# A change to a kernel

A Trainium2 kernel in Tile for eight cores. Each change is traced through the code before it is run; then its result is given, and at the end why.

## The inputs

From the reference program:

~~~python
kernel_name = 'mk_conv_preact_d1_conv_nchw256_54c41c'
~~~

The reference program's inputs, by name, type and shape, before any split over the cores:

~~~text
x: bfloat16 [64, 256, 28, 28]
L0_conv_M: bfloat16 [256, 256, 3, 3]
L0_conv_Z: bfloat16 [8, 256, 256, 3, 3]
L0_conv_alpha: bfloat16 [256, 1, 1]
L0_conv_rv: bfloat16 [1, 8]
~~~

## The kernel

This version passes the check below.

~~~python
import numpy as np
from concourse import mybir
from concourse.libnrt import PhysicalAddress, logical_to_physical_core_id
from concourse.replica_groups import get_dma_mask_from_physical
CORES = ("core_a", "core_b", "hbm")
BF = mybir.dt.bfloat16
F32 = mybir.dt.float32
F16 = mybir.dt.float16
ALU = mybir.AluOpType
ACT = mybir.ActivationFunctionType
AX = mybir.AxisListType
GROUPS = [list(range(8))]
SLOTS = 12
GROUP, LAG = 6, 3
ROUNDS = 32
CREDITS = -(-(ROUNDS - SLOTS) // GROUP)
Q = 392
NI = 8
HW = 784
T = 14
W = 28
ORDER = (0, 3, 1, 2)
def input_shard_spec():
    return {
        "x": (CORES, None, None, None),
        "L0_conv_M": (CORES, None, None, None),
        "L0_conv_Z": (None, CORES, None, None, None),
    }
def _tables():
    p = np.arange(128)[:, None]
    c = np.zeros((128, 169), np.float32)
    c[:, :128] = np.where(p // 8 == np.arange(128) // 8, -1.0, 0.0)
    c[:, 128:160] = p % 32 == np.arange(32)
    c[:, 160:168] = p // 32 == np.arange(8) % 3
    c[64:96, 168] = 1.0
    return c
def kernel(tc, ins, outs):
    nc = tc.nc
    x, M, Z = ins["x"], ins["L0_conv_M"], ins["L0_conv_Z"]
    alpha, rv = ins["L0_conv_alpha"], ins["L0_conv_rv"]
    out = outs[0]
    tab_d = nc.inline_tensor(_tables(), name="tables")
    from contextlib import ExitStack
    with ExitStack() as st:
        const = st.enter_context(tc.sbuf_pool(name="const", bufs=1))
        upool = st.enter_context(tc.sbuf_pool(name="u", bufs=3))
        rpool = st.enter_context(tc.sbuf_pool(name="r", bufs=2))
        tmp = st.enter_context(tc.sbuf_pool(name="tmp", bufs=2))
        opool = st.enter_context(tc.sbuf_pool(name="o", bufs=3))
        psum = st.enter_context(tc.psum_pool(name="ps", bufs=4))
        zt = [const.tile([96, 3, 1152], BF, name=f"zt{ic}") for ic in range(2)]
        xt = [const.tile([128, 2, HW], BF, name=f"x{i}") for i in range(NI)]
        tab = const.tile([128, 169], F32, name="tab")
        neg = const.tile([128, 128], BF, name="neg")
        rvb = const.tile([96, 8], BF, name="rvb")
        pk = const.tile([96, 9], F32, name="pk")
        coef = const.tile([96, 3], F32, name="coef")
        rsel = const.tile([96, 3, 32], BF, name="rsel")
        al_b = const.tile([128, 2], BF, name="al_b")
        al = const.tile([128, 2], F32, name="al")
        zero = const.tile([128, 512], BF, name="zero")
        gate = const.tile([1, 2], BF, name="gate")
        sg0 = const.tile([128, 1], BF, name="sg0")
        g1 = const.tile([128, 32, 6], BF, name="g1")
        gsum = const.tile([128, 32, 6], BF, name="gsum")
        wmine = [const.tile([128, 32, 6], BF, name=f"wm{q}") for q in range(4)]
        wall = [const.tile([128, 256, 6], BF, name=f"wall{q}") for q in range(4)]
        slots = [const.tile([128, 7, Q], BF, name=f"slot{k}")
                 for k in range(SLOTS)]
        zf = Z.rearrange("k o i a b -> (k o) (i a b)")
        mf = M.rearrange("o i a b -> o (i a b)")
        def load_x(eng, i):
            eng.dma_start(xt[i][:], x[i].rearrange("(h p) a b -> p h (a b)", p=128))
        st.enter_context(tc.manual_schedule())
        nc.vector.memset(zero[:], 0.0)
        nc.scalar.dma_start(tab[:], tab_d[:])
        for ic in range(2):
            cols = slice(ic * 1152, ic * 1152 + 1152)
            nc.sync.dma_start(zt[ic][:, 0:2, :], zf[0:192, cols].rearrange("(g p) f -> p g f", p=96))
            if ic == 0:
                nc.sync.dma_start(rvb[:], rv[0:1, :].to_broadcast([96, 8]))
            nc.sync.dma_start(zt[ic][0:64, 2, :], zf[192:256, cols])
            nc.sync.dma_start(zt[ic][64:96, 2, :], mf[:, cols])
        for i in range(3):
            load_x(nc.sync, i)
        with nc.allow_non_contiguous_dma(reason="two values per partition"):
            nc.gpsimd.dma_start(al_b[:], alpha.rearrange("(h p) a b -> p (h a b)", p=128))
        cc = st.enter_context(tc.collective(
            replica_groups=GROUPS, shared_outs=[w[:] for w in wall] + [s[:] for s in slots],
            sems=4 + ROUNDS + CREDITS))
        nc.scalar.activation(sg0[:], zero[:, 0:1], ACT.Sign)
        warm = psum.tile([128, 512], F32, name="warm", tag="A")
        for k in range(9):
            nc.tensor.matmul(warm[:], zero[:, 0:128], zero[:], start=True, stop=True)
        nc.vector.tensor_copy(pk[:, 8:9], tab[0:96, 168:169])
        nc.vector.tensor_tensor(pk[:, 0:8], rvb[:], tab[0:96, 160:168], op=ALU.mult)
        nc.vector.tensor_reduce(coef[:], pk[:].rearrange("p (g b) -> p g b", b=3), axis=AX.X, op=ALU.add)
        nc.vector.tensor_tensor(rsel[:], tab[0:96, 128:160].unsqueeze(1).to_broadcast([96, 3, 32]),
                                coef[:].unsqueeze(2).to_broadcast([96, 3, 32]), op=ALU.mult)
        nc.vector.tensor_copy(neg[:], tab[:, 0:128])
        for ic in range(2):
            wps = psum.tile([128, 512], F32, name="wps", tag="B")
            for tap in range(9):
                for g in range(3):
                    nc.tensor.matmul(
                        wps[:, tap * 32:tap * 32 + 32],
                        zt[ic][:, g, tap::9],
                        rsel[:, g, :],
                        start=(g == 0), stop=(g == 2),
                    )
            for ky, dst in ((0, wmine[0]), (2, wmine[3]), (1, g1)):
                nc.scalar.activation(
                    dst[:, :, 3 * ic:3 * ic + 3].rearrange("p j k -> p k j"),
                    wps[:, 96 * ky:96 * ky + 96].rearrange("p (k j) -> p k j", j=32), ACT.Sign)
        def gather(q):
            inc = cc.remote_dma_broadcast_einops(
                wall[q][:].rearrange("p (r j) c -> p r (j c)", r=8),
                wmine[q][:].rearrange("p j c -> p (j c)"),
                remote_sem=cc.sems[q], repeat="R p f -> S p R f")
            cc.wait_inc(cc.sems[q], inc, acquire=[wall[q][:]])
        gather(0)
        gather(3)
        def sums_on_pe(i):
            mps = psum.tile([128, 2, 112], F32, name="mps", tag="A")
            for ic in range(2):
                for c in range(7):
                    nc.tensor.matmul(mps[:, ic, :], neg[:], xt[i][:, ic, c * 112:c * 112 + 112],
                                     start=(c == 0), stop=(c == 6))
            return mps
        def reduced(mps):
            nsum = tmp.tile([128, 2], F32, name="nsum")
            nc.vector.tensor_reduce(nsum[:], mps[:], axis=AX.X, op=ALU.add)
            return nsum
        def sums_on_act(i, ic, part):
            junk = rpool.tile([128, HW], BF, name="junk", tag="junk")
            nc.scalar.activation(junk[:], xt[i][:, ic, :], ACT.Copy, accum_out=part[:, ic:ic + 1])
        def signs(i, r, nsum, ic, rows=slice(0, 28)):
            px = slice(W * rows.start, W * rows.stop)
            nc.scalar.activation(r[:, ic, px], xt[i][:, ic, px], ACT.Sign,
                                 bias=nsum[:, ic:ic + 1], scale=float(8 * HW))
        def new_r():
            return rpool.tile([128, 2, HW], BF, name="r")
        def new_u():
            return upool.tile([128, 2, 4, T, W], BF, name="u")
        def transform(r, u, pos, c=slice(0, 2), t0=0, t1=T):
            rr = r[:].rearrange("p c (t e w) -> p c t e w", t=T, e=2)
            ev, od = rr[:, c, :, 0, :], rr[:, c, :, 1, :]
            if pos == 0:
                a = max(t0, 1)
                nc.vector.tensor_tensor(u[:, c, 0, a:t1], od[:, :, a - 1:t1 - 1], od[:, :, a:t1], op=ALU.subtract)
                if t0 == 0:
                    nc.vector.tensor_scalar(u[:, c, 0, 0], od[:, :, 0], -1.0, None, op0=ALU.mult)
            elif pos == 3:
                b = min(t1, T - 1)
                nc.vector.tensor_tensor(u[:, c, 3, t0:b], ev[:, :, t0 + 1:b + 1], ev[:, :, t0:b], op=ALU.subtract)
                if t1 == T:
                    nc.vector.tensor_scalar(u[:, c, 3, T - 1], ev[:, :, T - 1], -1.0, None, op0=ALU.mult)
            else:
                nc.vector.tensor_tensor(u[:, c, pos, t0:t1], od[:, :, t0:t1], ev[:, :, t0:t1],
                                        op=ALU.add if pos == 1 else ALU.subtract)
        spans = {1: (slice(0, W), slice(0, W)), 0: (slice(1, W), slice(0, W - 1)),
                 2: (slice(0, W - 1), slice(1, W))}
        def banks():
            return (psum.tile([128, 2, 256], F32, name="pa", tag="A"),
                    psum.tile([128, 2, 256], F32, name="pb", tag="B"))
        def conv(step, u, acc, order, part=None):
            i, oh, t0, m = step
            pa, pb = acc
            dst = {1: pa[:, 0], 2: pa[:, 1], 0: pb[:, 0], 3: pb[:, 1]}
            for k, pos in enumerate(order):
                if part is not None and k == len(order) - 1:
                    nc.tensor.matmul(pb[:, 0, 200:202], tab[:, 0:128], part[:], start=True, stop=True)
                out_rows = dst[pos][:, 0:m * W].rearrange("p (t w) -> p t w", t=m)
                n = 0
                for ic in range(2):
                    for kx in (1, 0, 2):
                        so, si = spans[kx]
                        nc.tensor.matmul(
                            out_rows[:, :, so],
                            wall[pos][:, 128 * oh:128 * oh + 128, ic * 3 + kx],
                            u[:, ic, pos, t0:t0 + m, si],
                            start=(n == 0), stop=(n == 5),
                        )
                        n += 1
        def nsum_of(acc):
            nsum = tmp.tile([128, 2], F32, name="nsum")
            nc.vector.tensor_copy(nsum[:], acc[1][:, 0, 200:202])
            return nsum
        def output(step, acc, quick):
            i, oh, t0, m = step
            pa, pb = acc
            f = m * W
            ot = opool.tile([128, Q], BF, name="ot")
            c12 = tmp.tile([128, 2, 196], F16, name="c12")
            nc.scalar.copy(c12[:, :, 0:f], pa[:, :, 0:f])
            sd = tmp.tile([128, 2, 196], F16, name="sd")
            nc.vector.tensor_tensor(sd[:, 0, 0:f], c12[:, 0, 0:f], c12[:, 1, 0:f], op=ALU.add)
            nc.vector.tensor_tensor(sd[:, 1, 0:f], c12[:, 0, 0:f], c12[:, 1, 0:f], op=ALU.subtract)
            t2 = tmp.tile([128, 7, 2, W], F32, name="t2")
            sd_rows = sd[:, :, 0:f].rearrange("p e (t w) -> p e t w", t=m)
            pb_rows = pb[:, :, 0:f].rearrange("p e (t w) -> p e t w", t=m)
            x_px = xt[i][:, oh, 2 * W * t0:2 * W * t0 + 2 * f]
            if quick:
                x_rows = x_px.rearrange("p (t e w) -> p e t w", t=m, e=2)
                ot_rows = ot[:, 0:2 * f].rearrange("p (t e w) -> p e t w", t=m, e=2)
                for k in range(2):
                    nc.vector.scalar_tensor_tensor(
                        t2[:, 0:m, k], sd_rows[:, k], al[:, oh:oh + 1], x_rows[:, k], op0=ALU.mult, op1=ALU.add)
                for k in range(2):
                    nc.vector.scalar_tensor_tensor(
                        ot_rows[:, k], pb_rows[:, k], al[:, oh:oh + 1], t2[:, 0:m, k], op0=ALU.mult, op1=ALU.add)
                return ot
            nc.vector.tensor_tensor(t2[:, 0:m].rearrange("p t e w -> p e t w"), pb_rows, sd_rows, op=ALU.add)
            nc.vector.scalar_tensor_tensor(
                ot[:, 0:2 * f], t2[:, 0:m].rearrange("p t e w -> p (t e w)"), al[:, oh:oh + 1],
                x_px, op0=ALU.mult, op1=ALU.add)
            return ot
        o5 = out.rearrange("(r i) (h p) a b -> i h p r (a b)", r=8, p=128)
        credits, rounds = [], []
        def deliver(step, ot):
            i, oh, t0, m = step
            n = len(rounds)
            rounds.append(None)
            slot = slots[n % SLOTS]
            f = 2 * W * m
            px = slice(2 * W * t0, 2 * W * t0 + f)
            g, first = divmod(n - SLOTS, GROUP)
            if g >= 0 and first == 0:
                cc.wait_inc(cc.sems[4 + ROUNDS + g], credits[g], block_collective=True)
            for arm in tc.SwitchCoreId([mybir.EngineType.Pool, mybir.EngineType.SP], n=256):
                rank = arm.logical % 8
                root = arm.logical - rank
                def phys(r):
                    return logical_to_physical_core_id(root + r, arm.node_id_4, trn_type="TRN2")
                mask = [get_dma_mask_from_physical(phys(r), phys(0)) for r in range(8)]
                if rank:
                    dpa = PhysicalAddress.from_phys(phys(0), node_id=arm.node_id_4)
                    cc.remote_dma(slot[:, rank - 1, 0:f], ot[:, 0:f], remote_sem=cc.sems[4 + n],
                                  pid=dpa.pnc, routing_id=dpa.rid, dma_engine_mask=mask[rank])
                    if 0 < n < 4:
                        nc.sync.dma_start(gate[:], ot[0:1, 0:2])
                        load_x(nc.sync, 4 + n)
                else:
                    if n == 0:
                        for k in range(5, NI):
                            load_x(nc.gpsimd, k)
                    nc.sync.dma_start(o5[i, oh, :, 0, px], ot[:, 0:f])
                    cc.wait_inc(cc.sems[4 + n], sum(bin(m).count("1") for m in mask[1:]), acquire=[slot[:]])
                    nc.sync.dma_start(o5[i, oh, :, 1:8, px], slot[:, :, 0:f])
            g, left = divmod(n - LAG - GROUP + 1, GROUP)
            if left == 0 and 0 <= g < CREDITS:
                free = [slots[k % SLOTS][:] for k in range(GROUP * g, GROUP * g + GROUP)]
                credit = cc.remote_sem_update_broadcast(cc.sems[4 + ROUNDS + g], release=free)
                credits.append(credit.ins.remote_sem_inc())
        steps = [(i, oh, t0, 7) for i in range(NI) for t0 in (0, 7) for oh in range(2)]
        acc, rs, us, parts, nsums = {}, {}, {}, {}, {}
        def start(s):
            acc[s] = banks()
            conv(steps[s], us[steps[s][0]], acc[s], (1, 2, 0, 3), parts.get(s))
        i_of = lambda s: steps[s][0]
        def finish(s):
            deliver(steps[s], output(steps[s], acc[s], i_of(s) == NI - 1))
        before, behind = {}, {}
        total_at = {}
        def at(table, s, *what):
            table.setdefault(s, []).append(what)
        for j in range(2, NI):
            b = 4 * j
            total_at[j] = max(b - 8, 2)
            for ic in range(2):
                at(before, max(b - 10 + ic, 1), "sum", j, ic)
                at(behind, max(b - 8 + ic, 2 + ic), "sign", j, ic)
            for k, pos in enumerate((1, 2, 0, 3)):
                at(behind, max(b - 5 + k, 3 + k), "u", j, pos)
        sums = {}
        def prepare(what, j, k):
            if what == "sum":
                if k == 0:
                    sums[j] = tmp.tile([128, 2], F32, name="part")
                sums_on_act(j, k, sums[j])
                if k == 1:
                    parts[total_at[j]] = sums[j]
            elif what == "sign":
                if k == 0:
                    rs[j] = new_r()
                signs(j, rs[j], nsums[j], k)
            else:
                if j not in us:
                    us[j] = new_u()
                transform(rs[j], us[j], k)
        m0, m1 = sums_on_pe(0), sums_on_pe(1)
        nc.vector.tensor_tensor(gsum[:], wmine[0][:], wmine[3][:], op=ALU.add)
        nc.vector.tensor_tensor(gsum[:], gsum[:], g1[:], op=ALU.add)
        nc.vector.tensor_scalar(wmine[1][:], gsum[:], 0.5, None, op0=ALU.mult)
        gather(1)
        n0 = reduced(m0)
        nc.vector.tensor_tensor(wmine[2][:], wmine[1][:], g1[:], op=ALU.subtract)
        gather(2)
        rs[0], us[0], rs[1], us[1] = new_r(), new_u(), new_r(), new_u()
        for ic in range(2):
            signs(0, rs[0], n0, ic, slice(0, 16))
            transform(rs[0], us[0], 0, slice(ic, ic + 1), 0, 7)
        for pos in (3, 1, 2):
            transform(rs[0], us[0], pos, t1=7)
        n1 = reduced(m1)
        for ic in range(2):
            signs(0, rs[0], n0, ic, slice(16, 28))
        for i in (3, 4):
            load_x(nc.scalar, i)
        nc.vector.tensor_copy(al[:], al_b[:])
        for ic in range(2):
            signs(1, rs[1], n1, ic)
        acc[0], acc[1] = banks(), banks()
        for s, order in ((0, (0, 3)), (1, (0, 3)), (0, (1, 2)), (1, (1, 2))):
            conv(steps[s], us[0], acc[s], order)
        for s in range(len(steps)):
            for one in before.get(s, ()):
                prepare(*one)
            if s == 0:
                for pos in ORDER:
                    transform(rs[0], us[0], pos, t0=7)
            if 1 < s + 1 < len(steps):
                start(s + 1)
            for j, at_step in total_at.items():
                if at_step == s:
                    nsums[j] = nsum_of(acc[s])
            finish(s)
            if s in (0, 1):
                for pos in (1, 2) if s == 0 else (0, 3):
                    transform(rs[1], us[1], pos)
            for one in behind.get(s, ()):
                prepare(*one)
~~~

## The check

Each version is built for the chip and then run in the instruction-level simulator with its race detector on. The run must end, and the outputs must be finite and agree with the reference within bounds. A version can fail by a data race, a semaphore race, a deadlock, NaN or inf, wrong values, a read of memory that it has not written, or a refusal by the build. The simulator fills memory that was never written with NaN and refuses most reads of bytes that still belong to an earlier tile. Tile gives a tile its slot at its first write; tiles of one tag take their slots in the order in which the code first writes them, while other ready work may be reordered; a deadlock over slots is found when the kernel is built.

## Change 1, to the kernel above

~~~diff
--- before.py
+++ after.py
@@ -14,12 +14,13 @@
 GROUP, LAG = 6, 3
 ROUNDS = 32
 CREDITS = -(-(ROUNDS - SLOTS) // GROUP)
-Q = 392
+Q = 448
 NI = 8
 HW = 784
 T = 14
 W = 28
 ORDER = (0, 3, 1, 2)
+BIG = 4
 def input_shard_spec():
     return {
         "x": (CORES, None, None, None),
@@ -46,6 +47,7 @@
         upool = st.enter_context(tc.sbuf_pool(name="u", bufs=3))
         rpool = st.enter_context(tc.sbuf_pool(name="r", bufs=2))
         tmp = st.enter_context(tc.sbuf_pool(name="tmp", bufs=2))
+        once = st.enter_context(tc.sbuf_pool(name="once", bufs=1))
         opool = st.enter_context(tc.sbuf_pool(name="o", bufs=3))
         psum = st.enter_context(tc.psum_pool(name="ps", bufs=4))
         zt = [const.tile([96, 3, 1152], BF, name=f"zt{ic}") for ic in range(2)]
@@ -65,6 +67,11 @@
         gsum = const.tile([128, 32, 6], BF, name="gsum")
         wmine = [const.tile([128, 32, 6], BF, name=f"wm{q}") for q in range(4)]
         wall = [const.tile([128, 256, 6], BF, name=f"wall{q}") for q in range(4)]
+        wbig = {p: const.tile([128, 256, 6], BF, name=f"wbig{p}") for p in (3, 4)}
+        wtmp = [const.tile([128, 256, 6], BF, name=f"wtmp{k}") for k in range(2)]
+        ubig = const.tile([128, 2, 6, 7, W], BF, name="ubig")
+        r4 = const.tile([128, 2, HW], BF, name="r4")
+        al24 = const.tile([128, 2], F32, name="al24")
         slots = [const.tile([128, 7, Q], BF, name=f"slot{k}")
                  for k in range(SLOTS)]
         zf = Z.rearrange("k o i a b -> (k o) (i a b)")
@@ -158,6 +165,38 @@
             else:
                 nc.vector.tensor_tensor(u[:, c, pos, t0:t1], od[:, :, t0:t1], ev[:, :, t0:t1],
                                         op=ALU.add if pos == 1 else ALU.subtract)
+        def big_weights():
+            g, e = wtmp
+            for h in range(2):
+                o = slice(128 * h, 128 * h + 128)
+                yield lambda o=o: nc.vector.tensor_scalar(e[:, o], wall[3][:, o], 4.0, None, op0=ALU.mult)
+                yield lambda o=o: nc.gpsimd.tensor_tensor(g[:, o], wall[1][:, o], wall[2][:, o], op=ALU.subtract)
+                yield lambda o=o: nc.gpsimd.tensor_tensor(e[:, o], e[:, o], wall[0][:, o], op=ALU.add)
+                yield lambda o=o: nc.vector.tensor_scalar(g[:, o], g[:, o], 2.0, None, op0=ALU.mult)
+                yield lambda o=o: nc.gpsimd.tensor_tensor(wbig[3][:, o], e[:, o], g[:, o], op=ALU.add)
+                yield lambda o=o: nc.gpsimd.tensor_tensor(wbig[4][:, o], e[:, o], g[:, o], op=ALU.subtract)
+        def big_rows(r):
+            def rows(v):
+                v = v[:].rearrange("p c (t e w) -> p c t e w", t=7, e=4)
+                return (v[:, :, :, e, :] for e in range(4))
+            d1, d2, d3, d4 = rows(r)
+            f1, f2, f3, f4 = rows(r4)
+            u = [ubig[:, :, p] for p in range(6)]
+            s12, s34, q12, q43, a, b, c, f, h = (const.tile([128, 2, 7, W], BF, name=f"big{k}")[:] for k in range(9))
+            def tt(o, x0, x1, op):
+                return lambda: nc.gpsimd.tensor_tensor(o, x0, x1, op=op)
+            def scale(o, x0, k):
+                return lambda: nc.vector.tensor_scalar(o, x0, k, None, op0=ALU.mult)
+            add, sub = ALU.add, ALU.subtract
+            return [
+                scale(r4[:], r[:], 4.0),
+                tt(s12, f1, f2, add), tt(s34, d3, d4, add), tt(u[1], s34, s12, sub),
+                tt(q12, f1, f2, sub), tt(q43, d4, d3, sub), tt(u[2], q12, q43, add),
+                tt(a, d4, d2, sub), tt(b, d3, d1, sub), scale(b, b, 2.0), tt(u[3], a, b, add), tt(u[4], a, b, sub),
+                scale(c[:, :, 0], f2[:, :, 0], -1.0), tt(c[:, :, 1:7], f4[:, :, 0:6], f2[:, :, 1:7], sub), tt(u[0], c, a, add),
+                scale(f[:, :, 6], d3[:, :, 6], -1.0), tt(f[:, :, 0:6], d1[:, :, 1:7], d3[:, :, 0:6], sub),
+                tt(h, f1, f3, sub), tt(u[5], f, h, add),
+            ]
         spans = {1: (slice(0, W), slice(0, W)), 0: (slice(1, W), slice(0, W - 1)),
                  2: (slice(0, W - 1), slice(1, W))}
         def banks():
@@ -165,8 +204,13 @@
                     psum.tile([128, 2, 256], F32, name="pb", tag="B"))
         def conv(step, u, acc, order, part=None):
             i, oh, t0, m = step
-            pa, pb = acc
+            pa, pb = acc[:2]
             dst = {1: pa[:, 0], 2: pa[:, 1], 0: pb[:, 0], 3: pb[:, 1]}
+            weights = wall
+            if i == BIG:
+                pc = acc[2]
+                dst = {1: pa[:, 0], 2: pa[:, 1], 3: pc[:, 0], 4: pc[:, 1], 0: pb[:, 0], 5: pb[:, 1]}
+                weights = {0: wall[0], 1: wall[1], 2: wall[2], 3: wbig[3], 4: wbig[4], 5: wall[3]}
             for k, pos in enumerate(order):
                 if part is not None and k == len(order) - 1:
                     nc.tensor.matmul(pb[:, 0, 200:202], tab[:, 0:128], part[:], start=True, stop=True)
@@ -177,7 +221,7 @@
                         so, si = spans[kx]
                         nc.tensor.matmul(
                             out_rows[:, :, so],
-                            wall[pos][:, 128 * oh:128 * oh + 128, ic * 3 + kx],
+                            weights[pos][:, 128 * oh:128 * oh + 128, ic * 3 + kx],
                             u[:, ic, pos, t0:t0 + m, si],
                             start=(n == 0), stop=(n == 5),
                         )
@@ -215,15 +259,41 @@
                 ot[:, 0:2 * f], t2[:, 0:m].rearrange("p t e w -> p (t e w)"), al[:, oh:oh + 1],
                 x_px, op0=ALU.mult, op1=ALU.add)
             return ot
+        def output_big(step, acc):
+            i, oh, _, _ = step
+            pa, pb, pc = acc
+            c = tmp.tile([128, 2, 2, 196], F32, name="cbig")
+            nc.scalar.mul(c[:, 0], pa[:, :, 0:196], -8.0)
+            nc.scalar.copy(c[:, 1], pc[:, :, 0:196])
+            S = once.tile([128, 2, 196], F32, name="sbig")
+            D = once.tile([128, 2, 196], F32, name="dbig")
+            nc.vector.tensor_tensor(D[:], c[:, :, 0], c[:, :, 1], op=ALU.subtract)
+            nc.vector.tensor_tensor(S[:], c[:, :, 0], c[:, :, 1], op=ALU.add)
+            y = once.tile([128, 7, 4, W], F32, name="ybig")
+            e = [y[:, :, k] for k in range(4)]
+            def rows(v):
+                return v.rearrange("p (t w) -> p t w", t=7)
+            def stt(o, x0, k, x1):
+                nc.vector.scalar_tensor_tensor(o, rows(x0), k, x1, op0=ALU.mult, op1=ALU.add)
+            stt(e[1], D[:, 1], 2.0, rows(D[:, 0]))
+            stt(e[2], S[:, 1], 4.0, rows(S[:, 0]))
+            stt(e[3], D[:, 1], 8.0, rows(D[:, 0]))
+            nc.vector.tensor_tensor(e[0], rows(S[:, 0]), rows(S[:, 1]), op=ALU.add)
+            stt(e[0], pb[:, 0, 0:196], 6.0, e[0])
+            stt(e[3], pb[:, 1, 0:196], 24.0, e[3])
+            for px in (slice(0, 448), slice(448, HW)):
+                ot = opool.tile([128, Q], BF, name="ot")
+                nc.vector.scalar_tensor_tensor(
+                    ot[:, 0:px.stop - px.start], y[:].rearrange("p t e w -> p (t e w)")[:, px], al24[:, oh:oh + 1],
+                    xt[i][:, oh, px], op0=ALU.mult, op1=ALU.add)
+                deliver(i, oh, px, ot)
         o5 = out.rearrange("(r i) (h p) a b -> i h p r (a b)", r=8, p=128)
         credits, rounds = [], []
-        def deliver(step, ot):
-            i, oh, t0, m = step
+        def deliver(i, oh, px, ot):
             n = len(rounds)
             rounds.append(None)
             slot = slots[n % SLOTS]
-            f = 2 * W * m
-            px = slice(2 * W * t0, 2 * W * t0 + f)
+            f = px.stop - px.start
             g, first = divmod(n - SLOTS, GROUP)
             if g >= 0 and first == 0:
                 cc.wait_inc(cc.sems[4 + ROUNDS + g], credits[g], block_collective=True)
@@ -252,27 +322,43 @@
                 free = [slots[k % SLOTS][:] for k in range(GROUP * g, GROUP * g + GROUP)]
                 credit = cc.remote_sem_update_broadcast(cc.sems[4 + ROUNDS + g], release=free)
                 credits.append(credit.ins.remote_sem_inc())
-        steps = [(i, oh, t0, 7) for i in range(NI) for t0 in (0, 7) for oh in range(2)]
+        steps = [(i, oh, t0, 7) for i in range(NI) for t0 in ((0,) if i == BIG else (0, 7)) for oh in range(2)]
+        first = [next(s for s in range(len(steps)) if steps[s][0] == i) for i in range(NI)]
         acc, rs, us, parts, nsums = {}, {}, {}, {}, {}
         def start(s):
             acc[s] = banks()
-            conv(steps[s], us[steps[s][0]], acc[s], (1, 2, 0, 3), parts.get(s))
+            if i_of(s) == BIG:
+                acc[s] += (psum.tile([128, 2, 256], F32, name="pc", tag="A"),)
+                conv(steps[s], ubig, acc[s], (1, 2, 3, 4, 0, 5), parts.get(s))
+            else:
+                conv(steps[s], us[i_of(s)], acc[s], (1, 2, 0, 3), parts.get(s))
         i_of = lambda s: steps[s][0]
         def finish(s):
-            deliver(steps[s], output(steps[s], acc[s], i_of(s) == NI - 1))
+            if i_of(s) == BIG:
+                output_big(steps[s], acc[s])
+                return
+            i, oh, t0, m = steps[s]
+            px = slice(2 * W * t0, 2 * W * (t0 + m))
+            deliver(i, oh, px, output(steps[s], acc[s], i == NI - 1))
         before, behind = {}, {}
         total_at = {}
         def at(table, s, *what):
             table.setdefault(s, []).append(what)
         for j in range(2, NI):
-            b = 4 * j
+            b = first[j]
             total_at[j] = max(b - 8, 2)
             for ic in range(2):
                 at(before, max(b - 10 + ic, 1), "sum", j, ic)
                 at(behind, max(b - 8 + ic, 2 + ic), "sign", j, ic)
+            if j == BIG:
+                for k in range(19):
+                    at(behind, b - 7 + k // 3, "rows", j, k)
+                for k in range(12):
+                    at(behind, 2 + k // 2, "weights", j, k)
+                continue
             for k, pos in enumerate((1, 2, 0, 3)):
                 at(behind, max(b - 5 + k, 3 + k), "u", j, pos)
-        sums = {}
+        sums, many = {}, {}
         def prepare(what, j, k):
             if what == "sum":
                 if k == 0:
@@ -284,6 +370,14 @@
                 if k == 0:
                     rs[j] = new_r()
                 signs(j, rs[j], nsums[j], k)
+            elif what == "weights":
+                if k == 0:
+                    many[what] = list(big_weights())
+                many[what][k]()
+            elif what == "rows":
+                if k == 0:
+                    many[what] = big_rows(rs[j])
+                many[what][k]()
             else:
                 if j not in us:
                     us[j] = new_u()
@@ -308,6 +402,7 @@
         for i in (3, 4):
             load_x(nc.scalar, i)
         nc.vector.tensor_copy(al[:], al_b[:])
+        nc.vector.tensor_scalar(al24[:], al[:], 1.0 / 24, None, op0=ALU.mult)
         for ic in range(2):
             signs(1, rs[1], n1, ic)
         acc[0], acc[1] = banks(), banks()
~~~

### Trace

1. Hunks in order, without judgement.
 - Constants: `Q` 392→448, `BIG = 4`.
 - New pool `once`, bufs=1.
 - New const tiles `wbig3/4`, `wtmp0/1`, `ubig`, `r4`, `al24`. `slots` grow with `Q`.
 - `big_weights` is a generator of 12 closures. `big_rows` is a list of closures over 9 further tiles `big0..8`.
 - `conv` takes a third bank `pc` and a `weights` map when `i == BIG`.
 - `output_big` uses `cbig` (tmp) and `sbig`, `dbig`, `ybig` (once), and makes two deliveries.
 - `deliver` now takes `(i, oh, px, ot)`.
 - `steps` and `first`: image 4 has two steps of seven 4-row tiles. `start` and `finish` branch on `BIG`.
 - The schedule tables get "rows" (19 entries) and "weights" (12 entries), and `prepare` gets their branches. `al24` is computed after `al`.

2. SBUF space, bytes per partition.
 - const: zt 13824, xt 25088, tab 676, neg 256, small tiles with rsel and zero about 1298, g1 and gsum 768, wmine 1536, wall 12288, wbig 6144, wtmp 6144, ubig 4704, r4 3136, al24 8, slots 12·7·448·2 = 75264, big0..8 9·784 = 7056. Sum 158190.
 - u: 3·6272 = 18816. r: 2·(3136+1568) = 9408.
 - tmp: 2·(8+8+784+784+1568+3136) = 12576. once: 1568+1568+3136 = 6272. o: 3·896 = 2688.
 - Total 207950. The Trainium skill's SBUF page gives about 208 KiB usable, 212992. About 5042 bytes remain, and rounding about a dozen small tiles to 32 bytes takes roughly 400. The sum fits, provided nothing unseen claims several KiB.

3. Do the rounds still number 32? The steps are 7·4+2 = 30, and image 4's two steps deliver twice each: 28+4 = 32 = `ROUNDS`. `f` is 448 or 336 there and 392 elsewhere, all within `Q`. The name `first` inside `deliver` is a local from `g, first = divmod(...)` and does not disturb the list. The credit arithmetic depends only on `n`, so the semaphore indices are unchanged.

4. PSUM slots. Tag A has 4 banks. `first` = [0, 4, 8, 12, 16, 18, 22, 26].
 - Loop 15: `start(16)` takes pa16 and pc16 beside pa15, so three are live; then `finish(15)`.
 - Loop 16: `start(17)` takes pa17 and pc17; pa15's readers were already issued, so four are live.
 - Loop 17: `start(18)` takes a bank of step 16, whose readers came in `finish(16)`.
 Every required release precedes its claimant in program order, so no slot cycle appears.

5. Bank contents in `conv`. For BIG, dst is 1→pa0, 2→pa1, 3→pc0, 4→pc1, 0→pb0, 5→pb1, each 196 fp32 at offset 0 or 256. Groups run one after another, each closed by its sixth matmul before the next opens. A later `first_mm` clears bits, not data, per the PSUM page, so finished groups keep their sums.

6. Operand legality.
 - `big_rows` and `big_weights` put only SBUF tiles on `nc.gpsimd`, which the PSUM rule permits.
 - `output_big` has one PSUM tensor per instruction: `pb[:, 0, 0:196]` with `e[0]` in SBUF, then pb[:, 1] with `e[3]`.
 - `c[:, :, 0]` is [128, 2, 196], matching `D` and `S`.
 The operands are legal.

7. Weights. Entries k = 0..11 fall at behind steps 2 + k//2, that is 2 to 7. They read `wall[0..3]`, already acquired by the gathers. Both halves of `wbig` are written by the end of loop 7, long before step 16.

8. Totals and signs for image 4. b = 16, `total_at[4]` = 8, sums before 6 and 7, so `parts[8]` exists when loop 7 calls `start(8)`. Signs come behind 8 and 9. Row entry k=0 is also behind 9, but the sign entry was appended first, so `scale(r4[:], r[:], 4.0)` follows both signs. Image 5 (b = 18): total 10, sums 8 and 9, u 13..16, and `start(18)` is in loop 17. Image 7: total 18, sums 16 and 17. These are in time.

9. Slots of `r`, bufs=2. rs[6] takes rs[4]'s slot with its sign at behind 14. The last readers of rs[4] are entries k=15 and 16, at 16−7+5 = 14, appended earlier for j=4. Entry k=17 reads only `r4`. The reuse is ordered.

10. Is every plane of `ubig` written before `start(16)` reads it? Count the list in `big_rows`:
 - 0 scale r4
 - 1 s12, 2 s34, 3 u[1]
 - 4 q12, 5 q43, 6 u[2]
 - 7 a, 8 b, 9 scale b, 10 u[3], 11 u[4]
 - 12 scale c, 13 c, 14 u[0]
 - 15 scale f, 16 f
 - 17 h, 18 u[5]
 That is 19 entries, matching `range(19)`. `at(behind, b - 7 + k // 3, ...)` places k=0..2 at 9, k=9..11 at 12, k=15..17 at 14, and k=18 at 16−7+6 = 15.

11. Run loop s=15 by hand. Its order is: `before[15]`; `start(s + 1)`, hence `start(16)`; `finish(15)`; then `behind[15]`. `start(16)` traces `conv(steps[16], ubig, acc[16], (1, 2, 3, 4, 0, 5), ...)`. Its last position reads `u[:, ic, pos, t0:t0 + m, si]` with pos=5, that is `ubig[:, :, 5]`. The only writer, `tt(u[5], f, h, add)`, is entry 18 in `behind[15]`, traced after those matmuls. By contrast the ordinary "u" entries end at b−5+3 = b−2, one iteration sooner.

12. Could dependency tracking or reordering rescue the read? A read traced before a write is a write-after-read edge: it makes GpSimd wait for the matmuls and does not make the matmuls wait for GpSimd. No other line touches plane 5; `ubig` has one const slot and no memset. So the six pos=5 matmuls of step 16 read bytes that nothing has written, which the simulator holds as NaN. `start(17)`, in loop 16, comes after entry 18 and reads good data. If the read were let through, pb[:, 1] of step 16 would carry NaN into `e[3]` and the second image-4 row of results.

13. Weighing. Space, rounds, banks, weights and the `r` slots hold. The certain fault, on every schedule, is the read of `ubig[:, :, 5]` by step 16 before its first write. It is ordered by the tracker, so it is not a race. The forecast is a read of never-written memory, met at those matmuls, with NaN as its visible symptom if it is reported only later.

Verdict before the run: it reads memory that it has not written, or goes out of bounds (chance of passing: 3 in 100).

### Result

The version read memory that it had not written, or went out of bounds.

~~~text
concourse.bass_interp.WorkerFailure: Worker process crashed during simulation: 2 (exit code 1), 3 (exit code 1), 4 (exit code 1), 5 (exit code 1), 6 (exit code 1), 7 (exit code 1), 8 (exit code 1)
Worker 2 raised RuntimeError: Attempt to read data for sbuf tensor ubig_150 (id: 41) accessed memory that's uninitialized
(The other workers' errors are in this exception's `raised`, and on stderr.)
~~~

## Trying a fix

Steps 10 and 11 found it: the uninitialized read of `ubig_150` is plane 5, written by entry 18 behind loop 15, after `start(16)`. A repair can place that entry behind loop 14. The "weights" and "u" tables end early enough and need no change.

~~~diff
--- before.py
+++ after.py
@@ -353,5 +353,5 @@
             if j == BIG:
                 for k in range(19):
-                    at(behind, b - 7 + k // 3, "rows", j, k)
+                    at(behind, b - 7 + min(k // 3, 5), "rows", j, k)
                 for k in range(12):
                     at(behind, 2 + k // 2, "weights", j, k)
~~~

Entries 15 to 18 now run in order behind loop 14, so `f`, `h` and plane 5 are all written before `start(16)`. The first row entry stays behind both signs, and no tile or semaphore is added, so space and counts are unchanged. The remaining risk is a fault that the early read hid, in `output_big` or its two deliveries; the transform coefficients and the factor 1/24 agree on paper, which makes a pass likely. Chance of passing: 86 in 100.

The patched version passed the check.

The run confirms that issuing entry 18 behind loop 14 removes the unwritten read, and that nothing else in the change fails the check; the patched version was not run on a chip. The patch cures the fault. It gives up a little of the spread: loop 14 now issues four row entries instead of three, and loop 15 issues none. Placing entry 18 in `before[15]`, which runs ahead of `start(16)`, should also mend it (not run).

## Why change 1 failed

Tile takes the direction of a dependency from the order in which the code issues the two accesses. A reader issued before the only writer of its bytes is tracked as write-after-read: the writer waits for the reader and not the reverse. The message names the tensor but no plane or instruction; the plane and the reading matmuls come from the code's issue order, and the patch that moves only entry 18 bears them out. Before the change, the last "u" entry of each image from 2 on was issued at least one loop ahead of the `start` that needed it.

A chip would be harmed too. The matmuls would take whatever SBUF held, and step 16's `pb[:, 1]` would feed wrong numbers into `e[3]` (not run).

The trace in hindsight. Steps 10 and 11 decided it, by counting the entries and comparing the last one's place with `start(16)`. One phrase is false, in step 12: "the second image-4 row of results". `e[3]` is `y[:, :, 3]`, so the damage would be the fourth row of each four-row tile, for the first half of the output channels (oh = 0). The totals of 207950 bytes, 32 rounds and four live A banks recompute. The patched version settles the doubts on space, slots and the new operands under this check, since it differs from the failing one only in where entry 18 is issued. Step 2 left unseen allocations open, and the build accepted them. No second fault showed.

To carry over. When work is spread over loop steps by a formula such as `b - 7 + k // 3`, place its last entry by hand and compare it with the consumer's issue point. Here `start(16)` is issued in loop 15, ahead of that loop's `behind` entries.
